# A change to a kernel

A Trainium2 kernel in raw Bass. Each change is traced through the code before it is run; then its result is given, and at the end why.

## The inputs

From the reference program:

~~~python
kernel_name = 'mk_flamingo_gated_d2_seqx_r8_6e9c35'
~~~

The reference program's inputs, by name, type and shape:

~~~text
x: float32 [8, 128, 512]
ctx_4096: float32 [8, 128, 512]
mask_BxSxS2_bk0: bool [8, 128, 128]
g_xattn: float32 [2]
g_ffn: float32 [2]
L0_ffn_A_w: float32 [512, 512]
L0_ffn_B_w: float32 [512, 512]
L0_ffn_Wq_w: float32 [16, 512]
L0_ffn_keys: float32 [64, 16]
L1_xattn_position_bias: float32 [32, 128, 128]
L1_xattn_ln_weight: float32 [512]
L1_xattn_w_q: float32 [4096, 512]
L1_xattn_w_k: float32 [4096, 512]
L1_xattn_w_v: float32 [4096, 512]
L1_xattn_w_out: float32 [512, 4096]
L1_ffn_w1: int32 [5504, 64]
L1_ffn_s1: float32 [11008]
L1_ffn_w2: int32 [5504, 64]
L1_ffn_s2: float32 [11008]
L1_ffn_w3: int32 [5504, 64]
L1_ffn_s3: float32 [11008]
~~~

## The kernel

This version passes the check below. Parts that the changes do not touch are left out, as marked.

~~~python
from contextlib import ExitStack
import concourse.bass as bass
import concourse.mybir as mybir
F32 = mybir.dt.float32
F32R = mybir.dt.float32r
I32 = mybir.dt.int32
U8 = mybir.dt.uint8
ALU = mybir.AluOpType
ACT = mybir.ActivationFunctionType
AX = mybir.AxisListType
P = 128
B = 8
D = 512
DC = D // P
T = B * P
HALF = T // 2
HB = B // 2
NE, RANK, TOPK, RD = 64, 8, 16, 16
LORA_SCALE = 32 / TOPK
HEADS, DH = 32, 128
PAIRS = HEADS // 2
HID = 1376
HC = (HID + P - 1) // P
CHUNK = 2 * DC * P + D
SHIFTS = 10
EPS = 1e-5
FAR = 1e30
LOWEST = -3.0e38
TAKEN = -1.0e38
QK0, QK1, WV, WO = range(4)
BLK = 1024
(LN1_T, SIM, CONTEXT, LN2_T, ROUTE, EXPERTS, GATED_T, MIX, LN3_T) = range(9)
ORDER = [(LN1_T, 0), (LN1_T, 1), (SIM, 0), (SIM, 1), (CONTEXT, 0), (CONTEXT, 1), (LN2_T, 0), (ROUTE, 0),
         (LN2_T, 1), (ROUTE, 1), (EXPERTS, 0), (EXPERTS, 1), (GATED_T, 0), (GATED_T, 1), (MIX, 0),
         (MIX, 1), (LN3_T, 0), (LN3_T, 1)]
def gated_layers(nc, x, ctx, ctxT, mask, small, norm_w, wq_r, keysT, ab, weights, bias, words, scales, out):
    with ExitStack() as stack:
        def sb(name, shape, dt=F32):
            return stack.enter_context(nc.sbuf_tensor(name, shape, dt))
        def sem(name):
            return stack.enter_context(nc.semaphore(name))
        psum = stack.enter_context(nc.psum_tensor("psum", [P, 8, 512], F32))
        PS = [psum[:, i, :] for i in range(8)]
        X = sb("X", [P, B, D])
        XN = sb("XN", [P, B, D])
        xT_hi = sb("xT_hi", [P, DC, T], F32R)
        xT_lo = sb("xT_lo", [P, DC, T], F32R)
# ... lines 48 to 51 left out
        R = sb("R", [P, 19456], F32R)
# ... lines 53 to 56 left out
        stat = sb("stat", [P, B, 6])
# ... lines 58 to 72 left out
        def cut(t, at, *dims):
            n = 1
            for d in dims:
                n *= d
            v = t[:, at:at + n]
            if len(dims) == 2:
                v = v.rearrange("p (a b) -> p a b", a=dims[0])
            if len(dims) == 3:
                v = v.rearrange("p (a b c) -> p a b c", a=dims[0], b=dims[1])
            return v
# ... lines 83 to 89 left out
        def ab_part(half):
            def part(c):
                at = (8192, 12288)[c // 2] + 2048 * half + 1024 * (c % 2)
                return R[:, at:at + 1024]
            return part
# ... lines 95 to 104 left out
        def unit(u):
            return u % 2, u // 2
        V_FILLS = {0: (0, 1), 2: (6, 7)}
        O_FILLS = {1: range(2, 6), 3: range(8, 12)}
        def place(i, k, first):
            if first and k < 2:
                return k
            return k - 6 if i is PAIRS else k - 4
        def fills(i, k, first):
            return i * 12 + (place(i, k, first) + 1)
        def fill_bank(i, k, first):
            return 5 + place(i, k, first) % 3
        def half(h):
            return range(HB * h, HB * h + HB)
        def hid_bank(t, m):
            return (2 * t + m + 1) % 4
        f_hi, f_lo = R[:, 8192:8192 + CHUNK], R[:, 8192 + CHUNK:8192 + 2 * CHUNK]
        h_hi, h_lo = R[:, 0:1024], R[:, 1024:2048]
        rawT, rawC = cut(RAW1, 0, DC, T), cut(RAW2, 0, B, D)
        madd = cut(RAW2, 0, B, P)
        bm = [cut(RAW2, 1024, HB, P), cut(RAW2, 1536, HB, P)]
        S2 = cut(RAW2, 2048, HB, P)
        E = cut(RAW2, 2560, HB, P)
# ... lines 128 to 130 left out
        e0, s0 = XN[:, :, 0:P], XN[:, :, P:2 * P]
        y0 = cut(RAW2, 1024, HB, D)
        hbuf = [RAW2[:, 2560:3072], RAW2[:, 0:512]]
        fw = RAW1[:, 0:CHUNK + SHIFTS].bitcast(I32)
        fs = RAW1[:, 2048:2048 + CHUNK]
        fd = RAW2[:, 1024:1024 + CHUNK]
        nw = RAW2[:, 3584:4096]
        ld_x = [sem("ld_x0"), sem("ld_x1")]
        ld_small, ld_ctxT, ld_ctx, ld_ab, ld_mask, ld_bias = (
            sem(n) for n in ("ld_small", "ld_ctxT", "ld_ctx", "ld_ab", "ld_mask", "ld_bias"))
        ld_w = [sem(f"ld_w{i}") for i in range(4)]
        ident_ready = sem("ident_ready")
        const_hi, const_hi_v, const_lo_v, const_lo = (
# ... lines 144 to 157 left out
        w_ready = [sem(f"w_ready{i}") for i in range(4)]
        qk_done, qk_hi_s, qk_lo_s = sem("qk_done"), sem("qk_hi"), sem("qk_lo")
        sc_done, bm_ready, bm_free = sem("sc_done"), sem("bm_ready"), sem("bm_free")
        bm_summed = sem("bm_summed")
        max_s, nmx_s, exp_s, rs_s, p_s = (sem(n) for n in ("max_s", "nmx_s", "exp_s", "rs_s", "p_s"))
        pt_done, pt_hi_s, pt_lo_s = sem("pt_done"), sem("pt_hi"), sem("pt_lo")
        pv_done, pv_summed = sem("pv_done"), sem("pv_summed")
        at_hi_s, at_lo_s = sem("at_hi"), sem("at_lo")
        fill_done, v_hi_s, fill_free = sem("fill_done"), sem("v_hi"), sem("fill_free")
        ld_f, deq_s, f13_hi, f13_ready, f2_hi, f2_ready = (
            sem(n) for n in ("ld_f", "deq_s", "f13_hi", "f13_ready", "f2_hi", "f2_ready"))
        ab_done, silu_s, h_s, h_hi_s, h_lo_s = (
            sem(n) for n in ("ab_done", "silu_s", "h_s", "h_hi", "h_lo"))
        o_done, o_free = sem("o_done"), sem("o_free")
        stored = sem("stored")
        def grp(stage, b):
            return 1 + HB * ORDER.index((stage, b // HB)) + b % HB
        LAST0 = grp(LN3_T, B - 1)
        def bank(g):
            return (7, 6)[(g - grp(LN3_T, HB)) % 2] if grp(LN3_T, HB) <= g <= LAST0 else g % 8
        LN4 = LAST0 + 1
        block = stack.enter_context(nc.Block())
        @block.sync
        def _(sp):
# ... lines 182 to 200 left out
            with sp.Fori(1, PAIRS) as n:
                for k in (WV, QK0, QK1, WO):
                    sp.wait_ge(const_lo, 2 + DC)
                    sp.wait_ge(w_ready[k], n)
                    sp.dma_start(RAW1[:, k * BLK:(k + 1) * BLK],
                                 weights[bass.ds(n, 1), :, k * BLK:(k + 1) * BLK]).then_inc(ld_w[k], 16)
                sp.wait_ge(mask_ready, 1)
                sp.wait_ge(bm_ready, n * 4)
                sp.dma_start(bias_t, bias[bass.ds(n, 1)]).then_inc(ld_bias, 16)
            def load_chunk(j):
                sp.dma_start(fw, words[j]).then_inc(ld_f, 16)
                sp.dma_start(fs, scales[j]).then_inc(ld_f, 16)
            for k in range(4):
                sp.wait_ge(w_ready[k], PAIRS)
            load_chunk(0)
            with sp.Fori(1, HC) as j:
                sp.wait_ge(w_ready[WO], PAIRS)
                sp.wait_ge(deq_s, j * 7)
                load_chunk(bass.ds(j, 1))
            for b in range(B):
                sp.wait_ge(o_free, 4 + B * (HC - 1) + b + 1)
                sp.dma_start(out[b], X[:, b, :]).then_inc(stored, 16)
            sp.wait_ge(stored, 16 * B)
        @block.gpsimd
        def _(pool):
# ... lines 226 to 230 left out
            def const_lows(first, chunks, hi, lo, raw):
                for c in chunks:
                    pool.wait_ge(const_hi, first + c + 1)
                    pool.tensor_tensor(lo(c), raw(c), hi(c).bitcast(F32), ALU.subtract).then_inc(const_lo, 1)
            def inverse_root(n):
                for h in range(2):
                    o = slice(HB * h, HB * h + HB)
                    pool.wait_ge(stats_ready, 2 * n - 1 + h)
                    pool.tensor_tensor(rstd[:, o], vareps[:, o], mhalf[:, o], ALU.pow).then_inc(rstd_ready, 1)
# ... lines 240 to 244 left out
            def weight_lo(k, n):
                pool.wait_ge(w_hi_s[k], n + 1)
                pool.tensor_tensor(w_lo[k], RAW1[:, k * BLK:(k + 1) * BLK], w_hi[k].bitcast(F32),
                                   ALU.subtract).then_inc(w_ready[k], 1)
            weight_lo(WV, 0)
            weight_lo(QK0, 0)
# ... lines 251 to 259 left out
            def pair(i, more):
                pool.wait_ge(ld_bias, i * 16 + 16)
                for u in range(4):
                    h, t = unit(u)
                    pool.wait_ge(bm_free, i * 4 + (u + 1))
                    pool.tensor_tensor(bm[u % 2], madd[:, HB * t:HB * t + HB, :],
                                       bias_t[:, h:h + 1, :].broadcast_to([P, HB, P]),
                                       ALU.add).then_inc(bm_ready, 1)
                    if u == 0:
                        weight_lo(QK1, i)
                weight_lo(WO, i)
                if more:
                    weight_lo(QK0, i + 1)
                    weight_lo(WV, i + 1)
            with pool.Fori(0, PAIRS - 1) as i:
                pair(i, True)
            pair(PAIRS - 1, False)
            def lows(n):
                pool.wait_ge(f13_hi, n + 1)
                pool.tensor_tensor(f_lo[:, 0:2 * DC * P], fd[:, 0:2 * DC * P],
                                   f_hi[:, 0:2 * DC * P].bitcast(F32), ALU.subtract).then_inc(f13_ready, 1)
                pool.wait_ge(f2_hi, n + 1)
                pool.tensor_tensor(f_lo[:, 2 * DC * P:CHUNK], fd[:, 2 * DC * P:CHUNK],
                                   f_hi[:, 2 * DC * P:CHUNK].bitcast(F32), ALU.subtract).then_inc(f2_ready, 1)
            inverse_root(4)
            lows(0)
            with pool.Fori(1, HC) as j:
                lows(j)
        @block.scalar
        def _(act):
            def copy(o, i, **k):
                return act.activation(o, i, ACT.Copy, **k)
            act.wait_ge(ld_small, 48)
            act.activation(gate[:], par[:], ACT.Tanh).then_inc(gates_ready, 1)
            def normalise(n, h):
                act.wait_ge(nmr_ready, 2 * n - 1 + h)
                for b in range(HB * h, HB * h + HB):
                    act.activation(XN[:, b, :], X[:, b, :], ACT.Identity, bias=nmr[:, b:b + 1],
                                   scale=rstd[:, b:b + 1]).then_inc(xn_ready, 1)
            def hi_T(g, b, dst):
                act.wait_ge(filled, g + 1)
                copy(dst[:, :, b * P:(b + 1) * P], PS[bank(g)].rearrange("p (c t) -> p c t", c=DC)
                     ).then_inc(hi0, 1)
            act.wait_ge(filled, 1)
            normalise(1, 0)
            copy(g_hi, PS[0][:, 0:DC * NE].rearrange("p (c e) -> p c e", c=DC)).then_inc(hi0, 1)
            for b in range(HB):
                hi_T(grp(LN1_T, b), b, xT_hi)
# ... lines 308 to 311 left out
            for c in range(2):
                copy(cT_hi[:, c, :], rawT[:, c, :]).then_inc(const_hi, 1)
            act.wait_ge(ld_ctx, 16)
            for c in range(DC):
                copy(c_hi[:, 2 * c:2 * c + 2, :], rawC[:, 2 * c:2 * c + 2, :]).then_inc(const_hi, 1)
            for h in range(2):
                for b in half(h):
# ... lines 319 to 321 left out
                for b in half(h):
                    act.wait_ge(rsum_ready, b + 1)
                    copy(p_hi[:, b, :], e0[:, b, :], scale=rsum[:, b:b + 1]).then_inc(p_hi0, 1)
            act.wait_ge(ld_ab, 16)
            for c in range(DC):
                copy(ab_part(0)(c), RAW1[:, c * 1024:(c + 1) * 1024]).then_inc(const_hi, 1)
            for h in range(2):
                normalise(2, h)
# ... lines 330 to 336 left out
            def weight_hi(k, n):
                act.wait_ge(ld_w[k], n * 16 + 16)
                copy(w_hi[k], RAW1[:, k * BLK:(k + 1) * BLK]).then_inc(w_hi_s[k], 1)
            weight_hi(WV, 0)
            weight_hi(QK0, 0)
            normalise(3, 0)
            for b in half(0):
                hi_T(grp(LN3_T, b), b, xT_hi)
            def pT(i, u):
                act.wait_ge(pt_done, i * 4 + u)
                copy(pT_hi, PS[2].rearrange("p (a b) -> p a b", a=HB)).then_inc(pt_hi_s, 1)
            def attended(i, u):
                h, t = unit((u - 1) % 4)
                act.wait_ge(pv_summed, i * 4 + u)
                copy(at_hi[:, h, HALF * t:HALF * t + HALF].rearrange("p (a b) -> p a b", a=HB), E
                     ).then_inc(at_hi_s, 1)
            def pair(i, first=False, last=False):
                def value(k):
                    act.wait_ge(fill_done, fills(i, k, first))
                    n = k if k < 2 else k - 4
                    copy(v_hi[:, 2 * n:2 * n + 2, :], PS[fill_bank(i, k, first)].rearrange("p (a b) -> p a b", a=2)
                         ).then_inc(v_hi_s, 1)
                if first:
                    value(V_FILLS[0][0])
                for u in range(4):
                    act.wait_ge(qk_done, i * 8 + (2 * u + 1))
                    copy(q_hi, PS[0]).then_inc(qk_hi_s, 1)
                    if u > 0 or not first:
                        pT(i, u)
                    if u == 0:
                        weight_hi(QK1, i)
                    elif u == 2:
                        weight_hi(WO, i)
                    elif u == 3 and not last:
                        weight_hi(QK0, i + 1)
                    act.wait_ge(qk_done, i * 8 + (2 * u + 2))
                    copy(k_hi, PS[1].rearrange("p (a b) -> p a b", a=HB)).then_inc(qk_hi_s, 1)
                    if first and u == 0:
                        normalise(3, 1)
                    if first and u == 1:
                        hi_T(grp(LN3_T, 4), 4, xT_hi)
                        hi_T(grp(LN3_T, 5), 5, xT_hi)
                    if u > 0 or not first:
                        attended(i, u)
                    if first and u == 1:
                        hi_T(grp(LN3_T, 6), 6, xT_hi)
                        hi_T(grp(LN3_T, 7), 7, xT_hi)
                    if u in V_FILLS and not (first and u == 0):
                        value(V_FILLS[u][0])
                    act.wait_ge(nmx_s, i * 4 + (u + 1))
                    for b in range(HB):
                        exped = act.activation(E[:, b, :], S2[:, b, :], ACT.Exp, bias=u_nmx[:, b:b + 1],
                                               accum_out=u_sum[:, b:b + 1])
                    exped.then_inc(exp_s, 1)
                    if u == 3 and not last:
                        weight_hi(WV, i + 1)
                    if u in V_FILLS:
                        value(V_FILLS[u][1])
            pair(0, first=True)
            with act.Fori(1, PAIRS - 1) as i:
                pair(i)
            pair(PAIRS - 1, last=True)
            pT(PAIRS, 0)
            attended(PAIRS, 0)
            def split_13(n):
                act.wait_ge(deq_s, n * 7 + 7)
                copy(f_hi[:, 0:2 * DC * P], fd[:, 0:2 * DC * P]).then_inc(f13_hi, 1)
            def split_2(n):
                copy(f_hi[:, 2 * DC * P:CHUNK], fd[:, 2 * DC * P:CHUNK]).then_inc(f2_hi, 1)
            for h in range(2):
                normalise(4, h)
                if h == 0:
                    split_13(0)
                    split_2(0)
                for b in range(HB * h, HB * h + HB):
                    hi_T(LN4 + b, b, xT_hi)
            act.preload_act_table(ACT.Silu)
            def chunk(j, more):
                for t in range(2):
                    act.wait_ge(ab_done, j * 4 + (2 * t + 1))
                    act.activation(hbuf[t], PS[hid_bank(t, 0)], ACT.Silu).then_inc(silu_s, 1)
                    act.wait_ge(h_s, j * 2 + (t + 1))
                    copy(h_hi[:, HALF * t:HALF * t + HALF], hbuf[t]).then_inc(h_hi_s, 1)
                if more:
                    act.wait_ge(ab_done, j * 4 + 4)
                    split_13(j + 1)
                    act.wait_ge(o_done, j * 8 + 8)
                    split_2(j + 1)
            with act.Fori(0, HC - 1) as j:
# ... lines 426 to 428 left out
        def _(dve):
            own = [0]
            def step(ins):
                own[0] += 1
                return ins.then_inc(v0, 1)
            def settle():
                dve.wait_ge(v0, own[0])
            def sub(o, a, b):
                return dve.tensor_tensor(o, a, b.bitcast(F32), ALU.subtract)
            his = [0]
            def lo_T(g, b, hi, lo):
                his[0] += 1
                dve.wait_ge(hi0, his[0])
                sub(lo[:, :, b * P:(b + 1) * P], PS[bank(g)].rearrange("p (c t) -> p c t", c=DC),
                    hi[:, :, b * P:(b + 1) * P]).then_inc(drained, 1)
            def norm_stats(h):
                o = slice(HB * h, HB * h + HB)
                for b in half(h):
                    step(dve.bn_stats(stat[:, b, :], X[:, b, :]))
                settle()
                for b in half(h):
                    step(dve.bn_aggr(mv[:, b, :], stat[:, b, :]))
                settle()
                dve.tensor_scalar(vareps[:, o], mv[:, o, 1], EPS, None, ALU.add).then_inc(stats_ready, 1)
            def norm_shift(n, h):
                o = slice(HB * h, HB * h + HB)
                dve.wait_ge(rstd_ready, 2 * n - 1 + h)
                dve.scalar_tensor_tensor(nmr[:, o], mv[:, o, 0], -1.0, rstd[:, o], ALU.mult, ALU.mult
                                         ).then_inc(nmr_ready, 1)
# ... lines 458 to 462 left out
            his[0] = 1
            sub(g_lo, PS[0][:, 0:DC * NE].rearrange("p (c e) -> p c e", c=DC), g_hi).then_inc(drained, 1)
            for b in range(B):
                lo_T(grp(LN1_T, b), b, xT_hi, xT_lo)
                if b == HB - 1:
# ... lines 468 to 470 left out
                    for c in (2, 3):
                        dve.wait_ge(const_hi_v, c - 1)
                        sub(cT_lo[:, c, :], rawT[:, c, :], cT_hi[:, c, :]).then_inc(const_lo_v, 1)
            for c in range(2):
                dve.wait_ge(const_hi, c + 1)
                sub(cT_lo[:, c, :], rawT[:, c, :], cT_hi[:, c, :]).then_inc(const_lo_v, 1)
            for c in range(2):
                dve.wait_ge(const_hi, 2 + c + 1)
# ... lines 479 to 501 left out
            def add_in(g, b, k):
                dve.wait_ge(filled, g + 1)
                dve.scalar_tensor_tensor(X[:, b, :], PS[g % 8], gate[:, k:k + 1], X[:, b, :],
                                         ALU.mult, ALU.add).then_inc(drained, 1)
            def add_half_and_norm(stage, h, k, n):
                for b in half(h):
                    add_in(grp(stage, b), b, k)
                    if h == 1 and b == HB + 1:
                        norm_shift(n, 0)
                dve.wait_ge(drained, grp(stage, HB * h + HB - 1) + 1)
                norm_stats(h)
# ... lines 513 to 559 left out
            def rms_input(h):
                o = slice(HB * h, HB * h + HB)
                settle()
                step(dve.tensor_tensor(vareps[:, o], mv[:, o, 1], rstd[:, o], ALU.mult))
                settle()
                step(dve.tensor_tensor(vareps[:, o], vareps[:, o], rstd[:, o], ALU.mult))
                settle()
                dve.tensor_scalar(vareps[:, o], vareps[:, o], EPS, None, ALU.add).then_inc(rms_in, 1)
            def attention_residual(b):
                step(dve.scalar_tensor_tensor(X[:, b, :], XN[:, b, :], gate[:, 1:2], X[:, b, :],
                                              ALU.mult, ALU.add))
            def attention_input(b):
                dve.scalar_tensor_tensor(y0[:, b, :] if b < HB else XN[:, b, :], XN[:, b, :], rms[:, b:b + 1], nw,
                                         ALU.mult, ALU.mult).then_inc(y_ready, 1)
            dve.wait_ge(ld_mask, 32)
            dve.tensor_scalar(madd, mask8, -1.0, FAR, ALU.add, ALU.mult).then_inc(mask_ready, 1)
            step(dve.tensor_reduce(keep[:], mask8, AX.X, ALU.max))
            for b in half(0):
# ... lines 578 to 590 left out
            attention_input(3)
            add_in(grp(MIX, 7), 7, 2)
            dve.wait_ge(drained, grp(MIX, B - 1) + 1)
            for b in half(0):
                lo_T(grp(LN3_T, b), b, xT_hi, xT_lo)
            norm_stats(1)
            def dequantise(n):
                dve.wait_ge(ld_f, n * 32 + 32)
                W13 = slice(0, 2 * DC * P)
                w2 = fw[:, 2 * DC * P:CHUNK].rearrange("p (m r) -> p r m", r=4)
                for k in range(5):
                    part = fw[:, W13] if k == 0 else w2[:, k - 1, :]
                    s = CHUNK + 2 * k
                    dve.tensor_scalar(part, part, fw[:, s:s + 1], fw[:, s + 1:s + 2],
                                      ALU.logical_shift_left, ALU.arith_shift_right).then_inc(deq_s, 1)
                dve.wait_ge(deq_s, n * 7 + 5)
                dve.tensor_tensor(fd[:, W13], fw[:, W13], fs[:, W13], ALU.mult).then_inc(deq_s, 1)
                dve.tensor_tensor(fd[:, 2 * DC * P:CHUNK], fw[:, 2 * DC * P:CHUNK], fs[:, 2 * DC * P:CHUNK],
                                  ALU.mult).then_inc(deq_s, 1)
            def pT(i, u):
                dve.wait_ge(pt_hi_s, i * 4 + u)
                sub(pT_lo, PS[2].rearrange("p (a b) -> p a b", a=HB), pT_hi).then_inc(pt_lo_s, 1)
            def attended(i, u):
                h, t = unit((u - 1) % 4)
                at = slice(HALF * t, HALF * t + HALF)
                dve.wait_ge(pv_done, i * 4 + u)
                dve.tensor_reduce(E, sc.rearrange("p b (s q) -> p b q s", s=2), AX.X, ALU.add).then_inc(pv_summed, 1)
                dve.wait_ge(at_hi_s, i * 4 + u)
                sub(at_lo[:, h, at].rearrange("p (a b) -> p a b", a=HB), E,
                    at_hi[:, h, at].rearrange("p (a b) -> p a b", a=HB)).then_inc(at_lo_s, 1)
            def add_out(i, k, first=False):
                n = k + 2 if k < 6 else k - 8
                dve.wait_ge(fill_done, fills(i, k, first))
                dve.scalar_tensor_tensor(X[:, n, :], PS[fill_bank(i, k, first)], gate[:, 1:2], X[:, n, :],
                                         ALU.mult, ALU.add).then_inc(fill_free, 1)
            def pair(i, first=False, last=False):
                def value(k):
                    n = k if k < 2 else k - 4
                    dve.wait_ge(v_hi_s, i * 4 + (n + 1))
                    sub(v_lo[:, 2 * n:2 * n + 2, :], PS[fill_bank(i, k, first)].rearrange("p (a b) -> p a b", a=2),
                        v_hi[:, 2 * n:2 * n + 2, :]).then_inc(fill_free, 1)
                def maxima(u):
                    dve.wait_ge(sc_done, i * 4 + (u + 1))
# ... lines 634 to 641 left out
                    dve.wait_ge(max_s, i * 16 + (4 * u + 4))
                    dve.tensor_scalar(u_nmx[:], u_max[:], -1.0, None, ALU.mult).then_inc(nmx_s, 1)
                    dve.sem_inc(bm_free, 1)
                def normed(u):
                    t = unit(u)[1]
                    dve.wait_ge(exp_s, i * 4 + (u + 1))
                    dve.reciprocal(u_rs[:], u_sum[:]).then_inc(rs_s, 1)
                    dve.wait_ge(rs_s, i * 8 + (2 * u + 1))
                    dve.tensor_tensor(u_rs[:], u_rs[:], keep[:, HB * t:HB * t + HB], ALU.mult).then_inc(rs_s, 1)
                    dve.wait_ge(rs_s, i * 8 + (2 * u + 2))
                    dve.tensor_tensor(E, E, u_rs[:].rearrange("p (a o) -> p a o", o=1).broadcast_to([P, HB, P]),
                                      ALU.mult).then_inc(p_s, 1)
                if first:
                    value(V_FILLS[0][0])
                for u in range(4):
                    dve.wait_ge(qk_hi_s, i * 8 + (2 * u + 1))
                    sub(q_lo, PS[0], q_hi).then_inc(qk_lo_s, 1)
                    if first and u == 0:
                        norm_shift(3, 1)
                        rms_input(1)
                    if u > 0 or not first:
                        pT(i, u)
                    dve.wait_ge(qk_hi_s, i * 8 + (2 * u + 2))
                    sub(k_lo, PS[1].rearrange("p (a b) -> p a b", a=HB), k_hi).then_inc(qk_lo_s, 1)
                    if first and u == 1:
                        for b in (4, 5):
                            lo_T(grp(LN3_T, b), b, xT_hi, xT_lo)
                    if u > 0 or not first:
                        attended(i, u)
# ... lines 671 to 677 left out
                    if first and u == 0:
                        dve.wait_ge(xn_ready, 3 * B)
                        for b in half(1):
                            attention_residual(b)
                    for k in outs[1:2]:
                        add_out(i, k, first)
                    if u in V_FILLS and not (first and u == 0):
                        value(V_FILLS[u][0])
                    normed(u)
                    for k in outs[2:4]:
                        add_out(i, k, first)
                    if u in V_FILLS:
                        value(V_FILLS[u][1])
# ... lines 691 to 697 left out
                            attention_residual(b)
                        settle()
            pair(0, first=True)
            with dve.Fori(1, PAIRS - 1) as i:
                pair(i)
            pair(PAIRS - 1, last=True)
            pT(PAIRS, 0)
            dve.wait_ge(fill_free, 3 + 12 * PAIRS - 4)
            norm_stats(0)
            attended(PAIRS, 0)
            norm_shift(4, 0)
            dequantise(0)
            for k in O_FILLS[1]:
                add_out(PAIRS, k)
            dve.wait_ge(fill_free, 3 + 12 * PAIRS)
            norm_stats(1)
            for b in half(0):
                lo_T(LN4 + b, b, xT_hi, xT_lo)
            norm_shift(4, 1)
            for b in half(1):
                lo_T(LN4 + b, b, xT_hi, xT_lo)
            def hidden(j, t):
                dve.wait_ge(silu_s, j * 2 + (t + 1))
                dve.wait_ge(ab_done, j * 4 + (2 * t + 2))
                dve.tensor_tensor(hbuf[t], PS[hid_bank(t, 1)], hbuf[t], ALU.mult).then_inc(h_s, 1)
            def hidden_lo(j, t):
                dve.wait_ge(h_hi_s, j * 2 + (t + 1))
                at = slice(HALF * t, HALF * t + HALF)
                sub(h_lo[:, at], hbuf[t], h_hi[:, at]).then_inc(h_lo_s, 1)
            def chunk(j, more):
                if more:
                    dve.wait_ge(f13_ready, j + 1)
                    dve.wait_ge(f2_ready, j + 1)
                    dequantise(j + 1)
                hidden(j, 0)
                hidden_lo(j, 0)
                hidden(j, 1)
                hidden_lo(j, 1)
                for n in range(B):
                    dve.wait_ge(o_done, j * 8 + (n + 1))
                    dve.scalar_tensor_tensor(X[:, n, :], PS[4 + n % 4], gate[:, 3:4], X[:, n, :],
                                             ALU.mult, ALU.add).then_inc(o_free, 1)
            with dve.Fori(0, HC - 1) as j:
                chunk(j, True)
            chunk(HC - 1, False)
        @block.tensor
        def _(pe):
            def split_mm(o, wh, wl, mh, ml, first, last):
                pe.matmul(o, wh, mh, start=first, stop=False)
                pe.matmul(o, wh, ml, start=False, stop=False)
                return pe.matmul(o, wl, mh, start=False, stop=last)
            def claim(g):
                if g >= 8:
                    pe.wait_ge(drained, g - 7)
                if grp(LN3_T, HB + 2) <= g <= LAST0:
                    pe.wait_ge(drained, g - 1)
                return PS[bank(g)]
            def transpose_tile(g, b, src=XN):
                ps = claim(g)
                for c in range(DC):
                    last = pe.transpose(ps[:, c * P:(c + 1) * P], src[:, b, c * P:(c + 1) * P], ident[:])
                last.then_inc(filled, 1)
            pe.wait_ge(ld_small, 48)
            for c in range(DC):
                last = pe.matmul(PS[0][:, c * NE:(c + 1) * NE], wqr[:, c * P:(c + 1) * P], kyT,
                                 start=True, stop=True)
            last.then_inc(filled, 1)
            pe.wait_ge(ident_ready, 3)
            def product(g, ps, b, src_hi, src_lo, m_hi, m_lo):
                t = slice(b * P, (b + 1) * P)
                for c in range(DC):
                    last = split_mm(ps, src_hi[:, c, t], src_lo[:, c, t], m_hi(c), m_lo(c), c == 0, c == DC - 1)
                last.then_inc(filled, 1)
            def both_halves(g, ps, b, m):
                t = slice(b * P, (b + 1) * P)
                for c in range(DC):
                    pe.matmul(ps, xT_hi[:, c, t], m(c), start=c == 0, stop=False)
                    last = pe.matmul(ps, xT_lo[:, c, t], m(c), start=False, stop=c == DC - 1)
                last.then_inc(filled, 1)
# ... lines 777 to 817 left out
            def transpose_p(i, u):
                pe.wait_ge(p_s, i * 4 + u)
                for b in range(HB):
                    last = pe.transpose(PS[2][:, b * P:(b + 1) * P], E[:, b, :], ident[:])
                last.then_inc(pt_done, 1)
            def attend(i, u, first=False):
                h, t = unit((u - 1) % 4)
                v = slice(h * DH, (h + 1) * DH)
                pe.wait_ge(pt_lo_s, i * 4 + u)
                if h == 0:
                    pe.wait_ge(fill_free, 3 + fills(i, V_FILLS[2 * t][1], first))
                for b in range(HB):
                    n = HB * t + b
                    pe.matmul(sc[:, b, :], v_hi[:, n, v], pp[:, b, :], start=True, stop=False)
                    last = pe.matmul(sc[:, b, :], v_lo[:, n, v], pp[:, b, :], start=False, stop=True)
                last.then_inc(pv_done, 1)
            def output_tile(i, k, h, first=False):
                n = k + 2 if k < 6 else k - 8
                if h == 0:
                    pe.wait_ge(fill_free, fills(i, k, first))
                t = slice(n * P, (n + 1) * P)
                w = slice(h * D, (h + 1) * D)
                last = split_mm(PS[fill_bank(i, k, first)], at_hi[:, h, t], at_lo[:, h, t], w_hi[WO][:, w],
                                w_lo[WO][:, w], h == 0, h == 1)
                if h == 1:
                    last.then_inc(fill_done, 1)
            def pair(i, first=False):
                def project(u, s):
                    h, half_ = unit(u)
                    hi, lo = (xT_hi, xT_lo) if s == 0 else (cT_hi, cT_lo)
                    t = slice(HALF * half_, HALF * half_ + HALF)
                    for c in range(DC):
                        w = slice((s * DC + c) * P, (s * DC + c + 1) * P)
                        last = split_mm(PS[s], w_hi[h][:, w], w_lo[h][:, w], hi[:, c, t], lo[:, c, t],
                                        c == 0, c == DC - 1)
                    last.then_inc(qk_done, 1)
                def value(k, part):
                    a, cs = part // 2, range(DC // 2 * (part % 2), DC // 2 * (part % 2 + 1))
                    n = 2 * (k if k < 2 else k - 4) + a
                    if part == 0:
                        pe.wait_ge(fill_free, fills(i, k, first))
                    t = slice(n * P, (n + 1) * P)
                    for c in cs:
                        w = slice(c * 256, (c + 1) * 256)
                        last = split_mm(PS[fill_bank(i, k, first)][:, a * 256:(a + 1) * 256], cT_hi[:, c, t],
                                        cT_lo[:, c, t], w_hi[WV][:, w], w_lo[WV][:, w], c == 0, c == DC - 1)
                    if part == 3:
                        last.then_inc(fill_done, 1)
                def scores(u):
                    pe.wait_ge(qk_lo_s, i * 8 + (2 * u + 2))
                    if u > 0 or not first:
                        pe.wait_ge(pv_summed, i * 4 + u)
                    for b in range(HB):
                        t = slice(b * P, (b + 1) * P)
                        pe.matmul(sc[:, b, :], q_hi[:, t], kk[:, b, :], start=True, stop=False)
                        last = pe.matmul(sc[:, b, :], q_lo[:, t], kk[:, b, :], start=False, stop=True)
                    last.then_inc(sc_done, 1)
                def input_tile(b):
                    pe.wait_ge(y_ready, b + 1)
                    transpose_tile(grp(LN3_T, b), b)
                def row_fills(u, eighth):
                    if u in V_FILLS:
                        value(V_FILLS[u][eighth // 4], eighth % 4)
                    elif u == 3 or not first:
                        output_tile(i, O_FILLS[u][eighth // 2], eighth % 2, first)
# ... lines 883 to 887 left out
                for u in range(4):
                    if first and u == 2:
                        pe.wait_ge(drained, LAST0 + 1)
                    if u < 2:
                        pe.wait_ge(w_ready[u], i + 1)
                    project(u, 0)
                    if u > 0 or not first:
                        transpose_p(i, u)
                    project(u, 1)
                    if first and u == 1:
                        pe.wait_ge(fill_free, 3 + fills(i, V_FILLS[0][1], first))
                        input_tile(4)
                        input_tile(5)
# ... lines 901 to 905 left out
                    if u == 0:
                        pe.wait_ge(w_ready[WV], i + 1)
                    if u == 1 and not first:
                        pe.wait_ge(at_lo_s, i * 4)
                    if u == 3:
                        pe.wait_ge(w_ready[WO], i + 1)
                        pe.wait_ge(at_lo_s, i * 4 + 2)
                    start, cut_at = (4, 6) if first and u == 0 else (0, 3)
                    for eighth in range(start, cut_at):
                        row_fills(u, eighth)
                    scores(u)
                    for eighth in range(cut_at, 8):
                        row_fills(u, eighth)
            pair(0, first=True)
            with pe.Fori(1, PAIRS) as i:
                pair(i)
            transpose_p(PAIRS, 0)
            attend(PAIRS, 0)
            pe.wait_ge(at_lo_s, 4 * PAIRS)
            for k in O_FILLS[1]:
                output_tile(PAIRS, k, 0)
                output_tile(PAIRS, k, 1)
            pe.wait_ge(fill_free, 3 + 12 * PAIRS)
            for b in half(0):
                pe.wait_ge(xn_ready, 3 * B + b + 1)
                transpose_tile(LN4 + b, b)
            pe.wait_ge(drained, LN4 + HB)
            pe.sem_inc(o_free, 4)
            def hidden(j, t):
                at = slice(HALF * t, HALF * t + HALF)
                for m in range(2):
                    for c in range(DC):
                        w = slice((m * DC + c) * P, (m * DC + c + 1) * P)
                        last = split_mm(PS[hid_bank(t, m)], f_hi[:, w], f_lo[:, w], xT_hi[:, c, at],
                                        xT_lo[:, c, at], c == 0, c == DC - 1)
                    last.then_inc(ab_done, 1)
            def out(j):
                pe.wait_ge(f2_ready, j + 1)
                for n in range(B):
                    if n % HB == 0:
                        pe.wait_ge(h_lo_s, j * 2 + (n // HB + 1))
                    pe.wait_ge(o_free, j * 8 + (n + 1))
                    t = slice(n * P, (n + 1) * P)
                    w = slice(2 * DC * P, CHUNK)
                    split_mm(PS[4 + n % 4], h_hi[:, t], h_lo[:, t], f_hi[:, w], f_lo[:, w], True, True
                             ).then_inc(o_done, 1)
            pe.wait_ge(f13_ready, 1)
            hidden(0, 0)
            for b in half(1):
                pe.wait_ge(xn_ready, 3 * B + b + 1)
                transpose_tile(LN4 + b, b)
            pe.wait_ge(drained, LN4 + B)
            hidden(0, 1)
            out(0)
            with pe.Fori(1, HC) as j:
                pe.wait_ge(f13_ready, j + 1)
                hidden(j, 0)
                hidden(j, 1)
                out(j)
# ... lines 965 to 981 left out
    def spread(packed, s, rows, cols):
        n = np.arange(rows * cols).reshape(rows, cols)
        return packed[n // 128, n % 64].T, s[n // 64].T
    words = np.zeros((HC, P, CHUNK + SHIFTS), np.int32)
    scales = np.zeros((HC, P, CHUNK), np.float32)
    def hidden_chunks(m):
        m = np.pad(m, ((0, 0), (0, HC * P - HID)))
        return m.reshape(DC, P, HC, P).transpose(2, 1, 0, 3).reshape(HC, P, DC * P)
    for at, n in ((0, "1"), (DC * P, "3")):
# ... lines 991 to 1009 left out
def kernel(**inputs):
    import numpy as np
    from concourse import bacc
    from concourse.bass_utils import run_bass_kernel_spmd
    arrays = _layouts(np, {k: np.asarray(v) for k, v in inputs.items()})
    nc = bacc.Bacc("TRN2", target_bir_lowering=False, num_devices=1)
    aps = {k: nc.dram_tensor(f"in_{k}", v.shape, mybir.dt.from_np(v.dtype), kind="ExternalInput").ap()
           for k, v in arrays.items()}
    out = nc.dram_tensor("out_x", (B, P, D), F32, kind="ExternalOutput").ap()
    gated_layers(nc, out=out, **aps)
    result = run_bass_kernel_spmd(nc, [{f"in_{k}": v for k, v in arrays.items()}], core_ids=[0])
    return result.results[0]["out_x"]
~~~

## The check

Each version is built for the chip and then run in the instruction-level simulator with its race detector on. The run must end, and the outputs must be finite and agree with the reference within bounds. A version can fail by a data race, a semaphore race, a deadlock, NaN or inf, wrong values, a read of memory that it has not written, or a refusal by the build. The simulator fills memory that was never written with NaN and refuses most reads of bytes that still belong to an earlier tile.

## Change 1, to the kernel above

~~~diff
--- before.py
+++ after.py
@@ -113,11 +113,18 @@
         def fills(i, k, first):
             return i * 12 + (place(i, k, first) + 1)
         def fill_bank(i, k, first):
-            return 5 + place(i, k, first) % 3
+            return 0 if i is PAIRS and k == 5 else 5 + place(i, k, first) % 3
         def half(h):
             return range(HB * h, HB * h + HB)
         def hid_bank(t, m):
             return (2 * t + m + 1) % 4
+        H_PARTS = {0: (0,), 1: (1, 2)}
+        def h_cols(q):
+            return slice(0, HALF) if q == 0 else slice(HALF + (q - 1) * HALF // 2, HALF + q * HALF // 2)
+        def in_half(q):
+            return slice(0, HALF) if q == 0 else slice((q - 1) * HALF // 2, q * HALF // 2)
+        def h_part(q):
+            return hbuf[min(q, 1)][:, in_half(q)]
         f_hi, f_lo = R[:, 8192:8192 + CHUNK], R[:, 8192 + CHUNK:8192 + 2 * CHUNK]
         h_hi, h_lo = R[:, 0:1024], R[:, 1024:2048]
         rawT, rawC = cut(RAW1, 0, DC, T), cut(RAW2, 0, B, D)
@@ -134,6 +141,7 @@
         fw = RAW1[:, 0:CHUNK + SHIFTS].bitcast(I32)
         fs = RAW1[:, 2048:2048 + CHUNK]
         fd = RAW2[:, 1024:1024 + CHUNK]
+        fd0 = XN[:, HB:B, :].rearrange("p b d -> p (b d)")[:, 0:CHUNK]
         nw = RAW2[:, 3584:4096]
         ld_x = [sem("ld_x0"), sem("ld_x1")]
         ld_small, ld_ctxT, ld_ctx, ld_ab, ld_mask, ld_bias = (
@@ -164,8 +172,8 @@
         pv_done, pv_summed = sem("pv_done"), sem("pv_summed")
         at_hi_s, at_lo_s = sem("at_hi"), sem("at_lo")
         fill_done, v_hi_s, fill_free = sem("fill_done"), sem("v_hi"), sem("fill_free")
-        ld_f, deq_s, f13_hi, f13_ready, f2_hi, f2_ready = (
-            sem(n) for n in ("ld_f", "deq_s", "f13_hi", "f13_ready", "f2_hi", "f2_ready"))
+        ld_words, ld_scales, deq_s, f13_hi, f13_ready, f2_hi, f2_ready = (
+            sem(n) for n in ("ld_words", "ld_scales", "deq_s", "f13_hi", "f13_ready", "f2_hi", "f2_ready"))
         ab_done, silu_s, h_s, h_hi_s, h_lo_s = (
             sem(n) for n in ("ab_done", "silu_s", "h_s", "h_hi", "h_lo"))
         o_done, o_free = sem("o_done"), sem("o_free")
@@ -207,16 +215,17 @@
                 sp.wait_ge(mask_ready, 1)
                 sp.wait_ge(bm_ready, n * 4)
                 sp.dma_start(bias_t, bias[bass.ds(n, 1)]).then_inc(ld_bias, 16)
-            def load_chunk(j):
-                sp.dma_start(fw, words[j]).then_inc(ld_f, 16)
-                sp.dma_start(fs, scales[j]).then_inc(ld_f, 16)
-            for k in range(4):
+            for k in (QK0, QK1):
                 sp.wait_ge(w_ready[k], PAIRS)
-            load_chunk(0)
+            sp.dma_start(fw, words[0]).then_inc(ld_words, 16)
+            for k in (WV, WO):
+                sp.wait_ge(w_ready[k], PAIRS)
+            sp.dma_start(fs, scales[0]).then_inc(ld_scales, 16)
             with sp.Fori(1, HC) as j:
                 sp.wait_ge(w_ready[WO], PAIRS)
                 sp.wait_ge(deq_s, j * 7)
-                load_chunk(bass.ds(j, 1))
+                sp.dma_start(fw, words[bass.ds(j, 1)]).then_inc(ld_words, 16)
+                sp.dma_start(fs, scales[bass.ds(j, 1)]).then_inc(ld_scales, 16)
             for b in range(B):
                 sp.wait_ge(o_free, 4 + B * (HC - 1) + b + 1)
                 sp.dma_start(out[b], X[:, b, :]).then_inc(stored, 16)
@@ -274,15 +283,15 @@
             with pool.Fori(0, PAIRS - 1) as i:
                 pair(i, True)
             pair(PAIRS - 1, False)
-            def lows(n):
+            def lows(n, fd=fd):
                 pool.wait_ge(f13_hi, n + 1)
                 pool.tensor_tensor(f_lo[:, 0:2 * DC * P], fd[:, 0:2 * DC * P],
                                    f_hi[:, 0:2 * DC * P].bitcast(F32), ALU.subtract).then_inc(f13_ready, 1)
                 pool.wait_ge(f2_hi, n + 1)
                 pool.tensor_tensor(f_lo[:, 2 * DC * P:CHUNK], fd[:, 2 * DC * P:CHUNK],
                                    f_hi[:, 2 * DC * P:CHUNK].bitcast(F32), ALU.subtract).then_inc(f2_ready, 1)
+            lows(0, fd0)
             inverse_root(4)
-            lows(0)
             with pool.Fori(1, HC) as j:
                 lows(j)
         @block.scalar
@@ -342,6 +351,12 @@
             normalise(3, 0)
             for b in half(0):
                 hi_T(grp(LN3_T, b), b, xT_hi)
+            def split_13(n, fd=fd):
+                act.wait_ge(deq_s, n * 7 + 6)
+                copy(f_hi[:, 0:2 * DC * P], fd[:, 0:2 * DC * P]).then_inc(f13_hi, 1)
+            def split_2(n, fd=fd):
+                act.wait_ge(deq_s, n * 7 + 7)
+                copy(f_hi[:, 2 * DC * P:CHUNK], fd[:, 2 * DC * P:CHUNK]).then_inc(f2_hi, 1)
             def pT(i, u):
                 act.wait_ge(pt_done, i * 4 + u)
                 copy(pT_hi, PS[2].rearrange("p (a b) -> p a b", a=HB)).then_inc(pt_hi_s, 1)
@@ -383,12 +398,16 @@
                         hi_T(grp(LN3_T, 7), 7, xT_hi)
                     if u in V_FILLS and not (first and u == 0):
                         value(V_FILLS[u][0])
+                    if u == 3 and last:
+                        split_13(0, fd0)
                     act.wait_ge(nmx_s, i * 4 + (u + 1))
                     for b in range(HB):
                         exped = act.activation(E[:, b, :], S2[:, b, :], ACT.Exp, bias=u_nmx[:, b:b + 1],
                                                accum_out=u_sum[:, b:b + 1])
                     exped.then_inc(exp_s, 1)
-                    if u == 3 and not last:
+                    if u == 3 and last:
+                        split_2(0, fd0)
+                    elif u == 3:
                         weight_hi(WV, i + 1)
                     if u in V_FILLS:
                         value(V_FILLS[u][1])
@@ -398,25 +417,20 @@
             pair(PAIRS - 1, last=True)
             pT(PAIRS, 0)
             attended(PAIRS, 0)
-            def split_13(n):
-                act.wait_ge(deq_s, n * 7 + 7)
-                copy(f_hi[:, 0:2 * DC * P], fd[:, 0:2 * DC * P]).then_inc(f13_hi, 1)
-            def split_2(n):
-                copy(f_hi[:, 2 * DC * P:CHUNK], fd[:, 2 * DC * P:CHUNK]).then_inc(f2_hi, 1)
-            for h in range(2):
-                normalise(4, h)
-                if h == 0:
-                    split_13(0)
-                    split_2(0)
-                for b in range(HB * h, HB * h + HB):
-                    hi_T(LN4 + b, b, xT_hi)
+            normalise(4, 0)
+            for b in half(0):
+                hi_T(LN4 + b, b, xT_hi)
+            normalise(4, 1)
+            for b in half(1):
+                hi_T(LN4 + b, b, xT_hi)
             act.preload_act_table(ACT.Silu)
             def chunk(j, more):
                 for t in range(2):
                     act.wait_ge(ab_done, j * 4 + (2 * t + 1))
                     act.activation(hbuf[t], PS[hid_bank(t, 0)], ACT.Silu).then_inc(silu_s, 1)
-                    act.wait_ge(h_s, j * 2 + (t + 1))
-                    copy(h_hi[:, HALF * t:HALF * t + HALF], hbuf[t]).then_inc(h_hi_s, 1)
+                    for q in H_PARTS[t]:
+                        act.wait_ge(h_s, j * 3 + (q + 1))
+                        copy(h_hi[:, h_cols(q)], h_part(q)).then_inc(h_hi_s, 1)
                 if more:
                     act.wait_ge(ab_done, j * 4 + 4)
                     split_13(j + 1)
@@ -441,10 +455,14 @@
                 dve.wait_ge(hi0, his[0])
                 sub(lo[:, :, b * P:(b + 1) * P], PS[bank(g)].rearrange("p (c t) -> p c t", c=DC),
                     hi[:, :, b * P:(b + 1) * P]).then_inc(drained, 1)
+            def tile_stats(b):
+                step(dve.bn_stats(stat[:, b, :], X[:, b, :]))
             def norm_stats(h):
+                for b in half(h):
+                    tile_stats(b)
+                half_stats(h)
+            def half_stats(h):
                 o = slice(HB * h, HB * h + HB)
-                for b in half(h):
-                    step(dve.bn_stats(stat[:, b, :], X[:, b, :]))
                 settle()
                 for b in half(h):
                     step(dve.bn_aggr(mv[:, b, :], stat[:, b, :]))
@@ -594,19 +612,23 @@
             for b in half(0):
                 lo_T(grp(LN3_T, b), b, xT_hi, xT_lo)
             norm_stats(1)
-            def dequantise(n):
-                dve.wait_ge(ld_f, n * 32 + 32)
-                W13 = slice(0, 2 * DC * P)
+            def nibbles(n):
+                dve.wait_ge(ld_words, n * 16 + 16)
                 w2 = fw[:, 2 * DC * P:CHUNK].rearrange("p (m r) -> p r m", r=4)
                 for k in range(5):
-                    part = fw[:, W13] if k == 0 else w2[:, k - 1, :]
+                    part = fw[:, 0:2 * DC * P] if k == 0 else w2[:, k - 1, :]
                     s = CHUNK + 2 * k
                     dve.tensor_scalar(part, part, fw[:, s:s + 1], fw[:, s + 1:s + 2],
                                       ALU.logical_shift_left, ALU.arith_shift_right).then_inc(deq_s, 1)
+            W_PARTS = slice(0, 2 * DC * P), slice(2 * DC * P, CHUNK)
+            def scaled(n, part, fd=fd):
+                dve.wait_ge(ld_scales, n * 16 + 16)
                 dve.wait_ge(deq_s, n * 7 + 5)
-                dve.tensor_tensor(fd[:, W13], fw[:, W13], fs[:, W13], ALU.mult).then_inc(deq_s, 1)
-                dve.tensor_tensor(fd[:, 2 * DC * P:CHUNK], fw[:, 2 * DC * P:CHUNK], fs[:, 2 * DC * P:CHUNK],
-                                  ALU.mult).then_inc(deq_s, 1)
+                dve.tensor_tensor(fd[:, part], fw[:, part], fs[:, part], ALU.mult).then_inc(deq_s, 1)
+            def dequantise(n):
+                nibbles(n)
+                for part in W_PARTS:
+                    scaled(n, part)
             def pT(i, u):
                 dve.wait_ge(pt_hi_s, i * 4 + u)
                 sub(pT_lo, PS[2].rearrange("p (a b) -> p a b", a=HB), pT_hi).then_inc(pt_lo_s, 1)
@@ -623,6 +645,9 @@
                 dve.wait_ge(fill_done, fills(i, k, first))
                 dve.scalar_tensor_tensor(X[:, n, :], PS[fill_bank(i, k, first)], gate[:, 1:2], X[:, n, :],
                                          ALU.mult, ALU.add).then_inc(fill_free, 1)
+            def added_stats(k, i=PAIRS - 1):
+                dve.wait_ge(fill_free, 3 + fills(i, k, False))
+                tile_stats(k + 2 if k < 6 else k - 8)
             def pair(i, first=False, last=False):
                 def value(k):
                     n = k if k < 2 else k - 4
@@ -661,6 +686,10 @@
                         rms_input(1)
                     if u > 0 or not first:
                         pT(i, u)
+                    if u == 2 and last:
+                        nibbles(0)
+                    if u == 3 and last:
+                        scaled(0, W_PARTS[0], fd0)
                     dve.wait_ge(qk_hi_s, i * 8 + (2 * u + 2))
                     sub(k_lo, PS[1].rearrange("p (a b) -> p a b", a=HB), k_hi).then_inc(qk_lo_s, 1)
                     if first and u == 1:
@@ -681,6 +710,10 @@
                             attention_residual(b)
                     for k in outs[1:2]:
                         add_out(i, k, first)
+                    if u == 3 and last:
+                        scaled(0, W_PARTS[1], fd0)
+                        added_stats(8)
+                        added_stats(9)
                     if u in V_FILLS and not (first and u == 0):
                         value(V_FILLS[u][0])
                     normed(u)
@@ -701,29 +734,34 @@
             with dve.Fori(1, PAIRS - 1) as i:
                 pair(i)
             pair(PAIRS - 1, last=True)
+            added_stats(10)
             pT(PAIRS, 0)
-            dve.wait_ge(fill_free, 3 + 12 * PAIRS - 4)
-            norm_stats(0)
+            added_stats(11)
+            half_stats(0)
             attended(PAIRS, 0)
             norm_shift(4, 0)
-            dequantise(0)
-            for k in O_FILLS[1]:
+            for k in (2, 3):
                 add_out(PAIRS, k)
-            dve.wait_ge(fill_free, 3 + 12 * PAIRS)
-            norm_stats(1)
-            for b in half(0):
-                lo_T(LN4 + b, b, xT_hi, xT_lo)
+                added_stats(k, PAIRS)
+            for k in (4, 5):
+                for b in (2 * k - 8, 2 * k - 7):
+                    lo_T(LN4 + b, b, xT_hi, xT_lo)
+                add_out(PAIRS, k)
+                added_stats(k, PAIRS)
+            half_stats(1)
             norm_shift(4, 1)
             for b in half(1):
                 lo_T(LN4 + b, b, xT_hi, xT_lo)
             def hidden(j, t):
                 dve.wait_ge(silu_s, j * 2 + (t + 1))
                 dve.wait_ge(ab_done, j * 4 + (2 * t + 2))
-                dve.tensor_tensor(hbuf[t], PS[hid_bank(t, 1)], hbuf[t], ALU.mult).then_inc(h_s, 1)
+                for q in H_PARTS[t]:
+                    dve.tensor_tensor(h_part(q), PS[hid_bank(t, 1)][:, in_half(q)], h_part(q), ALU.mult
+                                      ).then_inc(h_s, 1)
             def hidden_lo(j, t):
-                dve.wait_ge(h_hi_s, j * 2 + (t + 1))
-                at = slice(HALF * t, HALF * t + HALF)
-                sub(h_lo[:, at], hbuf[t], h_hi[:, at]).then_inc(h_lo_s, 1)
+                for q in H_PARTS[t]:
+                    dve.wait_ge(h_hi_s, j * 3 + (q + 1))
+                    sub(h_lo[:, h_cols(q)], h_part(q), h_hi[:, h_cols(q)]).then_inc(h_lo_s, 1)
             def chunk(j, more):
                 if more:
                     dve.wait_ge(f13_ready, j + 1)
@@ -919,18 +957,21 @@
             pair(0, first=True)
             with pe.Fori(1, PAIRS) as i:
                 pair(i)
+            output_tile(PAIRS, 2, 0)
+            output_tile(PAIRS, 3, 0)
             transpose_p(PAIRS, 0)
+            output_tile(PAIRS, 4, 0)
+            output_tile(PAIRS, 5, 0)
             attend(PAIRS, 0)
             pe.wait_ge(at_lo_s, 4 * PAIRS)
-            for k in O_FILLS[1]:
-                output_tile(PAIRS, k, 0)
-                output_tile(PAIRS, k, 1)
-            pe.wait_ge(fill_free, 3 + 12 * PAIRS)
+            output_tile(PAIRS, 2, 1)
+            output_tile(PAIRS, 3, 1)
             for b in half(0):
                 pe.wait_ge(xn_ready, 3 * B + b + 1)
                 transpose_tile(LN4 + b, b)
+            output_tile(PAIRS, 4, 1)
+            output_tile(PAIRS, 5, 1)
             pe.wait_ge(drained, LN4 + HB)
-            pe.sem_inc(o_free, 4)
             def hidden(j, t):
                 at = slice(HALF * t, HALF * t + HALF)
                 for m in range(2):
@@ -942,8 +983,8 @@
             def out(j):
                 pe.wait_ge(f2_ready, j + 1)
                 for n in range(B):
-                    if n % HB == 0:
-                        pe.wait_ge(h_lo_s, j * 2 + (n // HB + 1))
+                    if n in (0, 4, 6):
+                        pe.wait_ge(h_lo_s, j * 3 + (0, 4, 6).index(n) + 1)
                     pe.wait_ge(o_free, j * 8 + (n + 1))
                     t = slice(n * P, (n + 1) * P)
                     w = slice(2 * DC * P, CHUNK)
@@ -951,10 +992,12 @@
                              ).then_inc(o_done, 1)
             pe.wait_ge(f13_ready, 1)
             hidden(0, 0)
+            pe.wait_ge(fill_free, 3 + 12 * PAIRS)
             for b in half(1):
                 pe.wait_ge(xn_ready, 3 * B + b + 1)
                 transpose_tile(LN4 + b, b)
             pe.wait_ge(drained, LN4 + B)
+            pe.sem_inc(o_free, 4)
             hidden(0, 1)
             out(0)
             with pe.Fori(1, HC) as j:
~~~

### Trace

**Step 1. Hunks in order.**
- `fill_bank`: k == 5 of `PAIRS` moves to PSUM bank 0. `H_PARTS`, `h_cols`, `in_half` and `h_part` split the hidden half t = 1 in two.
- `fd0`: an alias of XN[:, 4:8].
- `ld_f` becomes `ld_words` and `ld_scales`.
- SP: words load after QK0 and QK1 are split, scales after WV and WO.
- Pool: `lows(0, fd0)` comes before `inverse_root(4)`.
- ACT: `split_13` and `split_2` move into the last pair; the tail is unrolled; `h_s` counts 3 per chunk.
- DVE: `tile_stats`, `half_stats`, `nibbles`, `scaled` and `added_stats`; part of dequantisation moves into the last pair; the tail is reordered; `h_s` and `h_lo_s` count 3 per chunk.
- PE: the `PAIRS` output tiles are split, with the h = 0 parts issued early; `out` waits on three parts; `sem_inc(o_free, 4)` and a `fill_free` wait move.

**Step 2. Fill numbers.** `place` gives `k - 6 if i is PAIRS else k - 4`, and `fills` is i*12 + place + 1. Pair 0 has k = 0, 1, 6..11, so fills 1..8. Pair 1 has 9..20. Pair 15 has k = 0..11, so fills 177..188. For `PAIRS` (16), k = 2, 3, 4, 5 give 189, 190, 191, 192. Old banks: place -4, -3, -2, -1 mod 3 gives 7, 5, 6, 7. Tiles 2 and 5 shared bank 7; now tile 5 uses bank 0.

**Step 3. Loads and early dequantisation.** Does `fw` overwrite live weights? It covers RAW1 columns 0..1545, the QK0 and QK1 blocks, and SP waits `w_ready` 16 for both. `weight_lo(QK1, 15)` is issued at Pool's u = 0, so DVE's `nibbles(0)` at u = 2 can be met. `fs` covers 2048..3583, in WV and WO, whose `w_ready` 16 is waited. Pool reaches `weight_lo(WO, 15)` after its u = 3 mask add, which needs earlier `bm_free` increments; `maxima` is partly left out, but the passing pacing is unaltered. `weight_hi(WO)` is issued at ACT's u = 2, ahead of `split_13(0, fd0)`. No cycle shows here.

**Step 4. fd0 and f_hi.** XN[:, 4:8] was last used for the first pair's inputs. The next writer, `normalise(4, 1)`, needs `nmr_ready`, hence `rstd_ready` from `inverse_root(4)`, which Pool now issues after `lows(0, fd0)`. The ACT reads are covered by the same chain, since `lows(0, fd0)` waits for their `f13_hi` and `f2_hi`. `split_13` waits 6 and `split_2` waits 7, and `deq_s` gets 5 + 1 + 1. Where f_hi's bytes sit against the attention buffers depends on lines left out.

**Step 5. Early output tiles, data side.** `output_tile(PAIRS, 2, 0)` reads at_hi/at_lo head 0, columns from 512, written by `attended(15, 3)` with `at_lo_s` = 63. The printed PE wait is only `i * 4 + 2` = 62. Does anything else order it? The tile waits `fill_free` >= 189, and the release of fill 186 is DVE's `add_out(15, 9)` at u = 3, which stands after `attended(15, 3)` in DVE's queue. The Trainium skill calls that queue strict FIFO, and DVE itself waited `at_hi_s` 63. So the high part is ordered; the low part rests on that queue order.

**Step 6. The fill_free count.** `output_tile` is unchanged:
`if h == 0: pe.wait_ge(fill_free, fills(i, k, first))`, and `if h == 1: last.then_inc(fill_done, 1)`.
DVE releases are one per fill: `add_out` and `value` each give `fill_free` +1. Pair 0 gives 8, pairs 1..15 give 180, a total of 188, and the tail gives 4. The passing code waits for 3 + 192 = 195 after all 192 releases, so 3 come from elsewhere (a left-out line). A larger start is not consistent with `3 + fills` being used to mean that this very fill was released, as in `attend` and in the old `fill_free, 3 + 12 * PAIRS - 4`. Hence, before any `PAIRS` tile is released, the value is at most 3 + 188 = 191.

**Step 7. The PE tail with numbers.**
- `output_tile(PAIRS, 2, 0)`: needs 189, met by the release of fill 186.
- `output_tile(PAIRS, 3, 0)`: needs 190, met by fill 187.
- `transpose_p(PAIRS, 0)`: needs `p_s` 64, from `normed(3)`; met.
- `output_tile(PAIRS, 4, 0)`: needs 191, met by fill 188.
- `output_tile(PAIRS, 5, 0)`: needs 192, that is, the release of fill 189.

Who supplies the 192nd? `add_out(PAIRS, 2)` on DVE, which waits `fill_done` >= 189. The 189th `fill_done` comes from `output_tile(PAIRS, 2, 1)`, later on PE than the blocked wait. Bank 0 makes the storage free, but the wait still counts fills. The old tail finished each tile's h = 1 before the next tile's h = 0, so fill 189 could be released before tile 5 started.

**Step 8. Can DVE go round it?** After the pair, DVE runs `added_stats(10)`, `pT(PAIRS, 0)`, `added_stats(11)`, `half_stats(0)` and then `attended(PAIRS, 0)`, which waits `pv_done` 64. That increment is in `attend(PAIRS, 0)` on PE, again after the blocked tile. DVE never even reaches `add_out(PAIRS, 2)`. ACT waits in `attended` for `pv_summed` 64. SP waits in its loop for `deq_s` or `o_free`. No engine left can raise `fill_free`, so the cycle is closed on every schedule.

**Step 9. Remaining places.** The h parts cover columns 0..511, 512..767 and 768..1023; `out` waits 1, 2 and 3 of each three at n = 0, 4, 6, matching them. `o_free` 4 is given after `drained` LN4 + B, and only `out` and SP consume it. LN4's groups could reuse banks 5..7 or 0 while tiles 4 and 5 are open: LN4 = 73, so b = 0..3 use banks 1..4, and b = 4..7 use 5, 6, 7, 0, issued after `fill_free` 195. These close, though they are beyond the stall.

**Step 10. Weighing.** The possible ordering question of step 5 is closed by DVE's queue order. The certain fault is the wait for 192 in `output_tile(PAIRS, 5, 0)`, placed ahead of the PE work that leads to the 192nd increment. It depends on no timing. The forecast is that the run stops there with PE, DVE and ACT waiting on each other.

Verdict before the run: it deadlocks (chance of passing: 4 in 100).

### Result

The version deadlocked.

~~~text
DeadlockException: Deadlock detected!
simulate(): machine quiescent with 64 timeline(s) still parked — deadlock:
  core 0 I-1709: parked on SemWait { wait: SyncWait { sync_type: semaphore, id: 160, ant_name: Some("pv_done"), wait_mode: sem_ge_imm, wait_value: Some(64), wait_reg: None }, receive_overhead_ns: 7 }
  core 0 I-264: parked on SemWait { wait: SyncWait { sync_type: semaphore, id: 118, ant_name: Some("stats_ready"), wait_mode: sem_ge_imm, wait_value: Some(8), wait_reg: None }, receive_overhead_ns: 35 }
[cut]
~~~

## Trying a fix

Steps 7 and 8 found it: DVE's `pv_done` 64 and Pool's `stats_ready` 8 lie behind `output_tile(PAIRS, 5, 0)`, which waits `fill_free` 192. The message is cut before PE's line. Bank 0 needs no such wait, since `scores(3)` waited `qk_lo_s` 128. Step 5's operand gets an explicit wait.

~~~diff
--- before.py
+++ after.py
@@ -872,5 +872,5 @@
             def output_tile(i, k, h, first=False):
                 n = k + 2 if k < 6 else k - 8
-                if h == 0:
+                if h == 0 and fill_bank(i, k, first) != 0:
                     pe.wait_ge(fill_free, fills(i, k, first))
                 t = slice(n * P, (n + 1) * P)
@@ -958,4 +958,5 @@
             with pe.Fori(1, PAIRS) as i:
                 pair(i)
+            pe.wait_ge(at_lo_s, 4 * PAIRS - 1)
             output_tile(PAIRS, 2, 0)
             output_tile(PAIRS, 3, 0)
~~~

PE now passes tile 5 and reaches `attend(PAIRS, 0)`, which gives `pv_done` 64. The four open tiles lie in banks 7, 5, 6 and 0, and tiles 2 to 4 still wait for 189 to 191. The added wait for 63 is met by `attended(15, 3)`, before any tail work. No count changes. The risk is a hidden overlap of `f_hi` or `f_lo` with attention buffers, whose places are left out. Chance of passing: 85 in 100.

The patched version passed the check.

The run confirms that the stall is gone and no second fault shows; the patched version was not run on a chip. The patch cures the fault, keeps the early tiles and gives up no part of the change. The wait for `at_lo_s` 63 names a needed operand. The need for that wait is unproven. That bank 0 is free without the counted wait rests on the printed wait for `qk_lo_s` 128 and on `sc` not lying in bank 0, whose line is left out. The attention buffers that `f_hi` and `f_lo` might overlap are also in left-out lines.

## Why change 1 failed

The rule that decides, from the code, is that a wait blocks the later instructions of its engine, so a counted wait must not need an increment that they lead to. The Trainium skill's page "Debugging Trainium Hangs" lists unsatisfiable semaphore waits as a cause, so a chip would hang too (not run).

The old tail was safe: it ran `attend` first and finished tile 2 before starting tile 5.

The trace in hindsight. Steps 6 to 8 decide it and hold. Step 8 does not list Pool, whose wait in `inverse_root(4)` for h = 1 starves on the same stall; having got that far, it shows that `half_stats(0)` had already run.

Step 6 infers the start of 3 from the printed waits; the line that gives it is left out. Step 5 rests on the left-out `outs` and on DVE queue order, which the skill's FIFO statement gives for issue rather than completion; the patched version no longer leans on it, since PE waits for `at_lo_s` 63 itself. Step 4 leaves the place of `f_hi` against the attention buffers open; step 3 leans on the partly left-out `maxima`. The passing run found no fault at these places in the simulator.

To carry over. When work with a counted wait is issued earlier, recompute the wait, even if the buffer has moved to another bank: the count still orders the work behind earlier releases, and those it needs must not depend on instructions that now follow the wait on the same engine.
